# Moving the conditioning projections for both layers out of the prologue and into the last attention group

A Trainium2 kernel in raw Bass, reviewed for correctness before it was run.

## The reference

~~~python
import numpy as np
import jax
import jax.numpy as jnp
def _softmax(x, axis=-1):
    return jax.nn.softmax(x, axis=axis)
def _gelu(x):
    return jax.nn.gelu(x, approximate=True)
def _silu(x):
    return jax.nn.silu(x)
def _sigmoid(x):
    return jax.nn.sigmoid(x)
def _layernorm(x, axis=-1, eps=1e-05):
    m = jnp.mean(x, axis=axis, keepdims=True)
    v = jnp.var(x, axis=axis, keepdims=True)
    return (x - m) / jnp.sqrt(v + eps)
def _scatter_add(tgt, idx, src, axis=0):
    return tgt.at[idx].add(src)
def _segment_sum(src, seg, n):
    return jax.ops.segment_sum(src, seg, n)
kernel_name = 'mk_cond_seq_d2_seqx_r4_2e5cb8'
def setup_inputs(seed: int=0):
    np.random.seed(seed)
    _w = jnp.asarray
    def _rec_inputs():
        import jax
        import jax.numpy as jnp
        _rk = jax.random.key(seed)
        x = 7.22e-05 + 1 * jax.random.normal(jax.random.fold_in(_rk, 1), (2, 1024, 256), jnp.float32)
        _lenS = 1024 - jax.random.randint(jax.random.fold_in(_rk, 7), (2,), 0, max(1, 1024 // 4) + 1, jnp.int32)
        _lenS2 = 1024 - jax.random.randint(jax.random.fold_in(_rk, 8), (2,), 0, max(1, 1024 // 4) + 1, jnp.int32)
        cond_2048 = 0.00386106 + 1.00199 * jax.random.normal(jax.random.fold_in(_rk, 11), (2, 512), jnp.float32)
        _validS = jnp.arange(1024)[None, :] < _lenS[:, None]
        _validS2 = jnp.arange(1024)[None, :] < _lenS2[:, None]
        _causal = jnp.tril(jnp.ones((1024, 1024), dtype=bool))
        mask_BxS_ff1 = jnp.where(jnp.ones((2, 1024), dtype=bool), 1.0, 0.0).astype(jnp.float32)
        mask_BxSx1_fk1 = jnp.where(jnp.ones((2, 1024, 1), dtype=bool), 1.0, 0.0).astype(jnp.float32)
        return (x, cond_2048, mask_BxS_ff1, mask_BxSx1_fk1)
    x, cond_2048, mask_BxS_ff1, mask_BxSx1_fk1 = _rec_inputs()
    def _L0_cond_setup():
        import jax, jax.numpy as jnp
        import numpy as np
        B, T, D, H, TE = (8, 256, 256, 16, 512)
        LN_EPS = 1e-05
        def layer_norm(x, w, b):
            m = jnp.mean(x, axis=-1, keepdims=True)
            v = jnp.var(x, axis=-1, keepdims=True)
            return (x - m) / jnp.sqrt(v + LN_EPS) * w + b
        key = jax.random.key(seed)
        ks = jax.random.split(key, 8)
        s = lambda k, sh: jax.random.normal(k, sh, jnp.float32) * 0.02
        return dict(x=jax.random.normal(ks[0], (B, T, D), jnp.float32), emb=jax.random.normal(ks[1], (B, TE), jnp.float32), src_mask=jnp.ones((B, T), jnp.float32), norm_w=jnp.ones((D,), jnp.float32), norm_b=jnp.zeros((D,), jnp.float32), q_w=s(ks[2], (D, D)), q_b=jnp.zeros((D,), jnp.float32), k_w=s(ks[3], (D, D)), k_b=jnp.zeros((D,), jnp.float32), v_w=s(ks[4], (D, D)), v_b=jnp.zeros((D,), jnp.float32), emb_w=s(ks[5], (TE, 2 * D)), emb_b=jnp.zeros((2 * D,), jnp.float32), sb_norm_w=jnp.ones((D,), jnp.float32), sb_norm_b=jnp.zeros((D,), jnp.float32), out_w=s(ks[6], (D, D)), out_b=jnp.zeros((D,), jnp.float32))
    _L0_cond_all = _L0_cond_setup()
    _L0_cond_in = {k: v for k, v in _L0_cond_all.items() if k in ('norm_w', 'norm_b', 'q_w', 'q_b', 'k_w', 'k_b', 'v_w', 'v_b', 'emb_w', 'emb_b', 'sb_norm_w', 'sb_norm_b', 'out_w', 'out_b')}
    del _L0_cond_all
    def _L1_cond_setup():
        import jax, jax.numpy as jnp
        import numpy as np
        B, T, D, H, TE = (4, 512, 256, 8, 512)
        EPS = 1e-05
        def _ln(x, w, b):
            m = jnp.mean(x, axis=-1, keepdims=True)
            v = jnp.mean((x - m) ** 2, axis=-1, keepdims=True)
            return (x - m) * jax.lax.rsqrt(v + EPS) * w + b
        key = jax.random.key(seed)
        ks = jax.random.split(key, 16)
        s = 0.02
        inp = {'x': jax.random.normal(ks[0], (B, T, D), jnp.float32), 'emb': jax.random.normal(ks[1], (B, TE), jnp.float32), 'src_mask': (jax.random.uniform(ks[2], (B, T, 1)) > 0.2).astype(jnp.float32), 'num_head': H, 'ln_w': jnp.ones((D,), jnp.float32), 'ln_b': jnp.zeros((D,), jnp.float32), 'Wq': jax.random.normal(ks[3], (D, D), jnp.float32) * s, 'bq': jnp.zeros((D,), jnp.float32), 'Wk': jax.random.normal(ks[4], (D, D), jnp.float32) * s, 'bk': jnp.zeros((D,), jnp.float32), 'Wv': jax.random.normal(ks[5], (D, D), jnp.float32) * s, 'bv': jnp.zeros((D,), jnp.float32), 'W_emb': jax.random.normal(ks[6], (TE, 2 * D), jnp.float32) * s, 'b_emb': jnp.zeros((2 * D,), jnp.float32), 'ln2_w': jnp.ones((D,), jnp.float32), 'ln2_b': jnp.zeros((D,), jnp.float32), 'W_out': jax.random.normal(ks[7], (D, D), jnp.float32) * s, 'b_out': jnp.zeros((D,), jnp.float32)}
        return inp
    _L1_cond_all = _L1_cond_setup()
    _L1_cond_in = {k: v for k, v in _L1_cond_all.items() if k in ('ln_w', 'ln_b', 'Wq', 'bq', 'Wk', 'bk', 'Wv', 'bv', 'W_emb', 'b_emb', 'ln2_w', 'ln2_b', 'W_out', 'b_out')}
    del _L1_cond_all
    return {'x': x, 'cond_2048': cond_2048, 'mask_BxS_ff1': mask_BxS_ff1, 'mask_BxSx1_fk1': mask_BxSx1_fk1, 'L0_cond_norm_w': _L0_cond_in['norm_w'], 'L0_cond_norm_b': _L0_cond_in['norm_b'], 'L0_cond_q_w': _L0_cond_in['q_w'], 'L0_cond_q_b': _L0_cond_in['q_b'], 'L0_cond_k_w': _L0_cond_in['k_w'], 'L0_cond_k_b': _L0_cond_in['k_b'], 'L0_cond_v_w': _L0_cond_in['v_w'], 'L0_cond_v_b': _L0_cond_in['v_b'], 'L0_cond_emb_w': _L0_cond_in['emb_w'], 'L0_cond_emb_b': _L0_cond_in['emb_b'], 'L0_cond_sb_norm_w': _L0_cond_in['sb_norm_w'], 'L0_cond_sb_norm_b': _L0_cond_in['sb_norm_b'], 'L0_cond_out_w': _L0_cond_in['out_w'], 'L0_cond_out_b': _L0_cond_in['out_b'], 'L1_cond_ln_w': _L1_cond_in['ln_w'], 'L1_cond_ln_b': _L1_cond_in['ln_b'], 'L1_cond_Wq': _L1_cond_in['Wq'], 'L1_cond_bq': _L1_cond_in['bq'], 'L1_cond_Wk': _L1_cond_in['Wk'], 'L1_cond_bk': _L1_cond_in['bk'], 'L1_cond_Wv': _L1_cond_in['Wv'], 'L1_cond_bv': _L1_cond_in['bv'], 'L1_cond_W_emb': _L1_cond_in['W_emb'], 'L1_cond_b_emb': _L1_cond_in['b_emb'], 'L1_cond_ln2_w': _L1_cond_in['ln2_w'], 'L1_cond_ln2_b': _L1_cond_in['ln2_b'], 'L1_cond_W_out': _L1_cond_in['W_out'], 'L1_cond_b_out': _L1_cond_in['b_out']}
def reference(x, cond_2048, mask_BxS_ff1, mask_BxSx1_fk1, L0_cond_norm_w, L0_cond_norm_b, L0_cond_q_w, L0_cond_q_b, L0_cond_k_w, L0_cond_k_b, L0_cond_v_w, L0_cond_v_b, L0_cond_emb_w, L0_cond_emb_b, L0_cond_sb_norm_w, L0_cond_sb_norm_b, L0_cond_out_w, L0_cond_out_b, L1_cond_ln_w, L1_cond_ln_b, L1_cond_Wq, L1_cond_bq, L1_cond_Wk, L1_cond_bk, L1_cond_Wv, L1_cond_bv, L1_cond_W_emb, L1_cond_b_emb, L1_cond_ln2_w, L1_cond_ln2_b, L1_cond_W_out, L1_cond_b_out):
    import jax
    import jax.numpy as jnp
    def _L0_cond_ref(x, emb, src_mask, norm_w, norm_b, q_w, q_b, k_w, k_b, v_w, v_b, emb_w, emb_b, sb_norm_w, sb_norm_b, out_w, out_b):
        import jax, jax.numpy as jnp
        import numpy as np
        B, T, D, H, TE = (8, 256, 256, 16, 512)
        LN_EPS = 1e-05
        def layer_norm(x, w, b):
            m = jnp.mean(x, axis=-1, keepdims=True)
            v = jnp.var(x, axis=-1, keepdims=True)
            return (x - m) / jnp.sqrt(v + LN_EPS) * w + b
        Bx, Tx, Dx = x.shape
        xn = layer_norm(x, norm_w, norm_b)
        q = (xn @ q_w + q_b).reshape(Bx, Tx, H, -1)
        k = (xn @ k_w + k_b).reshape(Bx, Tx, H, -1)
        att = jnp.einsum('bnhl,bmhl->bnmh', q, k)
        mask = src_mask.reshape(Bx, 1, Tx, 1)
        att = att + (1.0 - mask) * -1000000.0
        att = jax.nn.softmax(att, axis=2)
        v = ((xn @ v_w + v_b) * src_mask[:, :, None]).reshape(Bx, Tx, H, -1)
        y = jnp.einsum('bnmh,bmhl->bnhl', att, v).reshape(Bx, Tx, Dx)
        e = jax.nn.silu(emb) @ emb_w + emb_b
        scale, shift = jnp.split(e[:, None, :], 2, axis=2)
        h = layer_norm(y, sb_norm_w, sb_norm_b) * (1.0 + scale) + shift
        h = jax.nn.silu(h) @ out_w + out_b
        return x + h
    def _L1_cond_ref(x, emb, src_mask, num_head, ln_w, ln_b, Wq, bq, Wk, bk, Wv, bv, W_emb, b_emb, ln2_w, ln2_b, W_out, b_out):
        import jax, jax.numpy as jnp
        import numpy as np
        B, T, D, H, TE = (4, 512, 256, 8, 512)
        EPS = 1e-05
        def _ln(x, w, b):
            m = jnp.mean(x, axis=-1, keepdims=True)
            v = jnp.mean((x - m) ** 2, axis=-1, keepdims=True)
            return (x - m) * jax.lax.rsqrt(v + EPS) * w + b
        b, t, d = x.shape
        h = num_head
        dh = d // h
        xn = _ln(x, ln_w, ln_b)
        q = xn @ Wq + bq
        k = xn @ Wk + bk + (1.0 - src_mask) * -1000000.0
        q = jax.nn.softmax(q.reshape(b, t, h, dh), axis=-1)
        k = jax.nn.softmax(k.reshape(b, t, h, dh), axis=1)
        v = ((xn @ Wv + bv) * src_mask).reshape(b, t, h, dh)
        att = jnp.einsum('bnhd,bnhl->bhdl', k, v)
        y = jnp.einsum('bnhd,bhdl->bnhl', q, att).reshape(b, t, d)
        emb_out = (jax.nn.silu(emb) @ W_emb + b_emb)[:, None, :]
        scale, shift = jnp.split(emb_out, 2, axis=2)
        hh = _ln(y, ln2_w, ln2_b) * (1.0 + scale) + shift
        hh = jax.nn.silu(hh) @ W_out + b_out
        return x + hh
    x = _L0_cond_ref(x, cond_2048, mask_BxS_ff1, L0_cond_norm_w, L0_cond_norm_b, L0_cond_q_w, L0_cond_q_b, L0_cond_k_w, L0_cond_k_b, L0_cond_v_w, L0_cond_v_b, L0_cond_emb_w, L0_cond_emb_b, L0_cond_sb_norm_w, L0_cond_sb_norm_b, L0_cond_out_w, L0_cond_out_b)
    x = _L1_cond_ref(x, cond_2048, mask_BxSx1_fk1, 8, L1_cond_ln_w, L1_cond_ln_b, L1_cond_Wq, L1_cond_bq, L1_cond_Wk, L1_cond_bk, L1_cond_Wv, L1_cond_bv, L1_cond_W_emb, L1_cond_b_emb, L1_cond_ln2_w, L1_cond_ln2_b, L1_cond_W_out, L1_cond_b_out)
    return x
_drawn_inputs = setup_inputs
def setup_inputs(seed=0):
    import zlib
    import numpy as np
    out = dict(_drawn_inputs(seed))
    spreads = {'L0_cond_norm_w': (1.0, 0.6),
     'L0_cond_norm_b': (0.0, 0.1),
     'L0_cond_q_b': (0.0, 0.8),
     'L0_cond_k_b': (0.0, 0.8),
     'L0_cond_v_b': (0.0, 0.1),
     'L0_cond_emb_b': (0.0, 0.1),
     'L0_cond_sb_norm_w': (1.0, 0.2),
     'L0_cond_sb_norm_b': (0.0, 0.318),
     'L0_cond_out_b': (0.0, 0.1),
     'L1_cond_ln_w': (1.0, 0.6),
     'L1_cond_ln_b': (0.0, 0.1),
     'L1_cond_bq': (0.0, 0.8),
     'L1_cond_bk': (0.0, 0.8),
     'L1_cond_bv': (0.0, 0.1),
     'L1_cond_b_emb': (0.0, 0.299),
     'L1_cond_ln2_w': (1.0, 0.2),
     'L1_cond_ln2_b': (0.0, 0.368),
     'L1_cond_b_out': (0.0, 0.1)}
    factors = {'L0_cond_q_w': 2.978, 'L0_cond_k_w': 2.732, 'L1_cond_Wq': 8.0, 'L1_cond_Wk': 8.0}
    for name, (base, spread) in spreads.items():
        noise = np.random.default_rng([zlib.crc32(name.encode()), seed]).standard_normal(out[name].shape)
        drawn = base * np.exp(spread * noise) if base else spread * noise
        out[name] = jnp.asarray(drawn.astype(out[name].dtype))
    for name, factor in factors.items():
        out[name] = (out[name] * factor).astype(out[name].dtype)
    return out
~~~

## The kernel before

This version passed the check below.

Parts that the change does not touch are left out, as marked.

~~~python
from contextlib import ExitStack
import numpy as np
import concourse.bass as bass
from concourse import mybir
def two_layer_conditioned_attention(
    nc: bass.Bass,
    x, cond, mask0, mask1,
    norm_w, norm_b, q_w, q_b, k_w, k_b, v_w, v_b, emb_w, emb_b, sb_norm_w, sb_norm_b, out_w, out_b,
    ln_w, ln_b, Wq, bq, Wk, bk, Wv, bv, W_emb, b_emb, ln2_w, ln2_b, W_out, b_out,
    out,
):
    F32, BF16 = mybir.dt.float32, mybir.dt.bfloat16
    ALU, ACT, AX = mybir.AluOpType, mybir.ActivationFunctionType, mybir.AxisListType
    B, T, D = x.shape
    P = 128
    NT = T // P
    KC = D // P
    HALF = 512
    NH = T // HALF
    H0, H1 = 16, 8
    DH0, DH1 = D // H0, D // H1
    GH = 4
    GC = GH * DH0
    HG = H0 // GH
    G = B * HG
    E = cond.shape[1]
    EC = E // P
    EPS = 1e-5
    BIG = 1e6
    BF16_ONES = float(np.array([0x3F803F80], np.uint32).view(np.float32)[0])
    Q_PART = [0, 0, 0, 1, 1, 2]
    K_PART = [0, 1, 2, 0, 1, 0]
    PARTS = 3
    ROW_MASK = len(Q_PART) * DH0
    ROW_MAX = ROW_MASK + PARTS
    ROWS = ROW_MAX + PARTS
    SLOTS = 3
    UNITS = GH * NT
    MAXES = UNITS * NH
# ... lines 40 to 42 left out
    COL = dict(zip(names, np.concatenate([[0], np.cumsum(sizes)[:-1]]).astype(int).tolist()))
    NV, NV0 = sum(sizes), COL["sb_w"]
    LN_STEPS = 2 * NT + 1
    TURN = (NT // 4) * KC
    RING = 4
    UNITS_A = HG * NH + NT // 2
    STAGES = {"out0": NT // 2, "keys": KC * NH, "queries": NT // 2, "values": NT // 2, "att": KC, "y": NT // 2, "out1": NT // 2}
# ... lines 50 to 55 left out
    LN = {(kind, b): i * B + b for i, kind in enumerate(("in0", "mid0", "in1", "mid1")) for b in range(B)}
    turns_order = [("in0", b) for b in range(B)] + [("mid0", b) for b in range(B)] + [("in1", b) for b in range(B)]
    turns_order += [(kind, b) for b in range(B) for kind in ("kT", "qT")] + [("mid1", b) for b in range(B)]
    TURN_NO = {key: i for i, key in enumerate(turns_order)}
    ctx = ExitStack()
    with ctx:
        def sb(name, shape, dt=F32):
            return ctx.enter_context(nc.sbuf_tensor(name, shape, dt))
        def sem(name):
            return ctx.enter_context(nc.semaphore(name))
# ... lines 66 to 112 left out
        TD = NT * D
# ... lines 114 to 132 left out
        bank = [ctx.enter_context(nc.psum_tensor(f"bank{i}", [P, 2 * HALF], F32)) for i in range(4)]
# ... lines 134 to 155 left out
        mask_rows = nc.dram_tensor("mask_rows", [PARTS, B, T], BF16, kind="Internal").ap()
        part_rows = nc.dram_tensor("part_rows", [G, P, PARTS, T], BF16, kind="Internal").ap()
        max_rows = nc.dram_tensor("max_rows", [PARTS, GH, T], BF16, kind="Internal").ap()
# ... lines 159 to 161 left out
        AHEAD = UNITS // NH
        RING_UNITS = MAXES + 2 + NH
        VALUES_TURNS = 4
        TURNS = NT * (GH * NH + VALUES_TURNS * NH)
        BESIDE_A = 3
# ... lines 167 to 171 left out
        def ring_plan(with_y, with_max, more):
# ... lines 173 to 182 left out
            return plan
        def ring_start(g):
            head = MAXES + 2 + AHEAD
            if isinstance(g, int):
# ... lines 187 to 189 left out
        STACKS = 2 * len(Q_PART) + 1
        @block.sync
        def _(sp):
# ... lines 193 to 219 left out
            def stack(g, slot):
# ... lines 221 to 224 left out
                sp.dma_start(ks[ROW_MASK:ROW_MAX, slot, :, :],
                             mask_rows[:, g // HG, :].unsqueeze(1).to_broadcast([PARTS, GH, T])).then_inc(stack_in, 16)
            def load_max(g, slot):
                sp.wait_ge(cparts_ready, g + 1)
# ... lines 229 to 245 left out
            for i, src in enumerate((emb_w, W_emb)):
                sp.dma_start(embw[:, i], src.rearrange("(e p) c -> p e c", p=P)).then_inc(embw_in, 16)
            for i, src in enumerate((Wq, Wk, Wv, W_out)):
                sp.dma_start(w1[:, i], src.rearrange("(k p) c -> p k c", p=P)).then_inc(late_in, 16)
            load_max(0, 0)
            def serve(g, refill):
                if refill:
                    sp.wait_ge(stack_in, (g + 2) * (16 * STACKS))
                    sp.wait_ge(sT_ready, g * UNITS + 4)
                    stack(g + 2, sp.snap((g + 2) % SLOTS))
                load_max(g + 1, sp.snap((g + 1) % SLOTS) if refill else (g + 1) % SLOTS)
            with sp.Fori(0, G - 2) as g:
                serve(g, True)
            sp.wait_ge(sT_ready, (G - 2) * UNITS + 4)
            sp.dma_start(mrows1, mask1.rearrange("b t o -> (b t o)").partition_broadcast(P)).then_inc(mrows_in, 16)
            serve(G - 2, False)
            for b in range(B):
                for half in range(2):
                    sp.wait_ge(pj_read, RING + stage_start("out1", b) + (half + 1) * NT // 4)
                    at = b * NT + half * NT // 2
                    sp.dma_start(tiles(out)[:, at:at + NT // 2, :], xs[:, at:at + NT // 2, :]).then_inc(stored, 16)
            sp.wait_ge(stored, 2 * B * 16)
        @block.gpsimd
        def _(pool):
# ... lines 270 to 284 left out
            with pool.Fori(0, B) as b:
                for u in range(HG * NH):
                    hg, n = u // NH, u % NH
                    pool.wait_ge(part2_ready, b * (HG * NH) + u + 1)
                    pool.tensor_tensor(parts[:, b * HG + hg, 2, n * HALF:(n + 1) * HALF], rest[:, u % 2, :],
                                       parts[:, b * HG + hg, 1, n * HALF:(n + 1) * HALF], op=ALU.subtract).then_inc(part3_ready, 1)
            pool.wait_ge(wv_in, 16 * 6)
            pool.wait_ge(z_ready, B * NT)
            for b in range(B):
                pool.tensor_tensor(xs[:, b * NT:(b + 1) * NT, :], xs[:, b * NT:(b + 1) * NT, :],
                                   bias_rows[:, 1:2, :].to_broadcast([P, NT, D]), op=ALU.add).then_inc(biased, 1)
            def stage_values(g):
                if not isinstance(g, int):
# ... lines 298 to 304 left out
            for b in range(B):
                pool.wait_ge(z_ready, (LN["in1", b] + 1) * NT)
                pool.tensor_tensor(xs[:, b * NT:(b + 1) * NT, :], xs[:, b * NT:(b + 1) * NT, :],
                                   bias_rows[:, 4:5, :].to_broadcast([P, NT, D]), op=ALU.add).then_inc(biased, 1)
        @block.scalar
        def _(act):
# ... lines 311 to 313 left out
            def scaled(kind, b, A, Bc, func):
                for i in range(TURN):
                    q, kc = i // KC, i % KC
                    act.wait_ge(turn_ready, TURN_NO[kind, b] * TURN + i + 1)
                    act.activation(hT[b][:, kc, q * HALF:(q + 1) * HALF], B8[i], func, scale=A(kc), bias=Bc(kc)).then_inc(turn_read, 1)
            def col(name, i):
                return cols[:, COL[name] + i:COL[name] + i + 1]
            act.wait_ge(cols_ready, 1)
            deviations("in0", 0)
            for b in range(B):
# ... lines 324 to 326 left out
                for u in range(HG * NH):
                    hg, n = u // NH, u % NH
                    dst = parts[:, b * HG + hg, :, n * HALF:(n + 1) * HALF]
                    act.wait_ge(pj_ready, b * UNITS_A + u + 1)
                    act.activation(dst[:, 0, :], B8[4 + u % 4], ACT.Identity, bias=col("qk_b", hg)).then_inc(part1_ready, 1)
                    act.wait_ge(pj_read, RING + b * UNITS_A + u + 1)
                    act.activation(dst[:, 1, :], rest[:, u % 2, :], ACT.Copy).then_inc(part2_ready, 1)
                for i in range(NT):
                    act.wait_ge(pj_read, RING + b * UNITS_A + HG * NH + i // 2 + 1)
                    act.activation(v_all[:, b * HG:(b + 1) * HG, i, :], vtmp[:, i // 2 % 2, i % 2 * D:(i % 2 + 1) * D].rearrange("p (g c) -> p g c", g=HG),
                                   ACT.Copy, scale=col("mask0", b * NT + i)).then_inc(v_ready, 1)
            act.wait_ge(cols_ready, 2)
            act.activation(scond[:, :, :], cols[:, COL["cond"]:COL["cond"] + B * EC], ACT.Silu).then_inc(scond_ready, 1)
            def attend(g, first=False, last_group=False):
                for u in range(UNITS):
                    c, j = u // GH, u % GH
                    act.wait_ge(sT_ready, g * UNITS + u + 1)
                    if j == 0 and c >= 2:
                        act.wait_ge(pv_done, g * NT + c - 1)
# ... lines 346 to 374 left out
            for b in range(B):
# ... lines 376 to 379 left out
                for i in range(TURN):
                    act.wait_ge(turn_ready, TURN_NO["kT", b] * TURN + i + 1)
                    act.activation(kN[b][:, 2 * i:2 * i + 2, :].rearrange("p t d -> p (t d)"), B8[i], ACT.Copy).then_inc(turn_read, 1)
                for i in range(NT):
                    act.wait_ge(pj_read, RING + stage_start("values", b) + i // 2 + 1)
                    act.activation(v1[b][:, i, :], v1[b][:, i, :], ACT.Copy, scale=col("mask1", b * NT + i)).then_inc(v1_ready, 1)
                for i in range(TURN):
                    n, kc = i // KC, i % KC
                    act.wait_ge(turn_ready, TURN_NO["qT", b] * TURN + i + 1)
                    act.activation(qT[b][:, kc, n * HALF:(n + 1) * HALF], B8[i], ACT.Copy).then_inc(turn_read, 1)
            for b in range(B):
                deviations("mid1", b)
# ... lines 392 to 394 left out
        def _(pe):
            def turn_bank(kind, b, i):
                k = TURN_NO[kind, b]
                if k > 0:
                    pe.wait_ge(turn_read, (k - 1) * TURN + i + 1)
                return B8[i]
            def ln_transposes(kind, b, z):
                for i in range(TURN):
# ... lines 403 to 406 left out
                    for t in range(4):
                        last = pe.transpose(o[:, t * P:(t + 1) * P], z[:, 4 * q + t, kc * P:(kc + 1) * P], ident[:, :])
                    last.then_inc(turn_ready, 1)
                pe.wait_ge(turn_read, (TURN_NO[kind, b] + 1) * TURN)
            def product(unit, pieces):
                pe.wait_ge(pj_read, unit + 1)
                for terms in pieces:
                    for i, (o, l, r) in enumerate(terms):
                        last = pe.matmul(o, l, r, start=(i == 0), stop=(i == len(terms) - 1))
                last.then_inc(pj_ready, 1)
            def rows_times(b, w, s, o):
                return [[(o[:, i * D:(i + 1) * D], hT[b][:, kc, (2 * s + i) * P:(2 * s + i + 1) * P], w[:, kc, :]) for kc in range(KC)]
                        for i in range(2)]
            def fill(kind, g, m, slot, at, i, banks=sN):
                o = banks[i % len(banks)]
                if kind == "neg" and m == 1:
                    return
                if not isinstance(at, int) or at + i >= len(banks):
                    pe.wait_ge(sN_read, at + i + 1 - len(banks))
                if kind == "max":
                    r, n = m // NH, m % NH
                    j, qt = r // NT, r % NT
                    pe.matmul(o, qs[0:ROW_MAX, slot, j, qt * P:(qt + 1) * P], ks[0:ROW_MAX, slot, j, n * HALF:(n + 1) * HALF],
                              start=True, stop=True).then_inc(sN_ready, 1)
                elif kind == "y":
                    pe.wait_ge(yT_ready, g + 1)
                    for t in range(4):
                        last = pe.transpose(o[:, t * P:(t + 1) * P], yT[:, (4 * m + t) * P:(4 * m + t + 1) * P], ident[:, :])
                    last.then_inc(sN_ready, 1)
                else:
                    pe.wait_ge(neg_ready, g + 1)
                    pe.transpose(o[0:UNITS, 0:P], negmax[:, :], ident[:, :]).then_inc(sN_ready, 2)
            def values(g, c, n):
                if n == 0:
                    pe.wait_ge(exp_done, g * UNITS + (c + 1) * GH)
                    if c == 0:
                        pe.wait_ge(vs_ready, g + 1)
                        if isinstance(g, int) and g == 0:
                            pe.wait_ge(mod_step, 2)
                        else:
                            pe.wait_ge(yT_ready, g)
                for j in range(GH):
                    last = pe.matmul(acc[32 * j:32 * j + 32, n * HALF:(n + 1) * HALF], vs[:, c, j, :], prob[:, c % 2, j, n * HALF:(n + 1) * HALF],
                                     start=(c == 0), stop=(c == NT - 1), skip_group_check=True)
                if n == NH - 1:
                    last.then_inc(pv_done, 1)
            def attend(g, slots, first=False, last_group=False, more=True):
                at = ring_start(g)
                plan = ring_plan(not first, not last_group, more)
                pe.wait_ge(cmax_in, (g + 1) * 16)
                if not last_group:
                    pe.wait_ge(stack_in, (g + 2) * (16 * STACKS))
                turn = done = 0
                def turns(k):
                    nonlocal turn, done
                    turn += k
                    while done < len(plan) and plan[done][0] * TURNS < turn * RING_UNITS:
                        i, kind, dg, m = plan[done]
                        if kind == "max" and dg == 2 and m == 0:
                            pe.wait_ge(stack_in, (g + 3) * (16 * STACKS))
                        fill(kind, g + dg, m, slots[max(dg, 0)], at, m if last_group else i)
                        done += 1
                for c in range(NT):
                    for j in range(GH):
                        u = c * GH + j
                        if u >= 2 or not first:
                            pe.wait_ge(exp_done, g * UNITS + u - 1)
                        for n in range(NH):
                            last = pe.matmul(sT[u % 2][:, n * HALF:(n + 1) * HALF], ks[0:ROWS, slots[0], j, c * P:(c + 1) * P],
                                             qs[0:ROWS, slots[0], j, n * HALF:(n + 1) * HALF], start=True, stop=True)
                            if n == NH - 1:
                                last.then_inc(sT_ready, 1)
                            turns(1)
                        if c > 0 and j % 2 == 1:
                            turns(VALUES_TURNS // 2)
                            values(g, c - 1, j // 2)
                            turns(VALUES_TURNS // 2)
                        if c == 0 and not first and 1 <= j <= NH:
                            turns(VALUES_TURNS // 2)
                            values(g - 1, NT - 1, j - 1)
                            turns(VALUES_TURNS // 2)
                assert first or turn == TURNS
                turns(TURNS)
                assert done == len(plan)
            pe.wait_ge(vec_in, 16 * 5)
            pe.wait_ge(ident_ready, 2)
            pe.transpose(B8[7][:, 0:NV0], vecs[:, :], ident[0:NV0, 0:NV0]).then_inc(vecT_ready, 1)
            pe.wait_ge(cols_ready, 1)
            for b in range(B):
                ln_transposes("in0", b, zs_in[b])
                if b == 0:
                    pe.wait_ge(w_in, 16 * 2 * KC)
                for u in range(UNITS_A):
                    hg, n, s = u // NH, u % NH, u - HG * NH
                    if b == 0 and s == 0:
                        pe.wait_ge(wv_in, 16 * 6)
                    if s < 0:
                        product(b * UNITS_A + u, [[(B8[4 + u % 4], wqk[:, kc, hg, :], hT[b][:, kc, n * HALF:(n + 1) * HALF]) for kc in range(KC)]])
                    else:
                        product(b * UNITS_A + u, rows_times(b, wv0, s, B8[4 + u % 4]))
                    if b == B - 1:
                        if u == 0:
                            pe.wait_ge(stack_in, 16 * STACKS)
                        for i, kind, g, m in prologue_share(u):
                            fill(kind, g, m, g, 0, i, B8[0:4])
                if b == 0:
                    pe.wait_ge(vec2_in, 16 * 11)
                    pe.transpose(B8[0][:, NV0:NV], vecs2[:, :], ident[0:NV - NV0, 0:NV - NV0]).then_inc(vecT_ready, 1)
                    pe.wait_ge(cols_ready, 2)
            def condition(k):
                if k == 0:
                    pe.wait_ge(pj_read, RING + B * UNITS_A)
                    pe.wait_ge(embw_in, 16 * 2)
                    pe.wait_ge(scond_ready, 1)
                l, oc = k // (2 * KC), k % (2 * KC)
                for e in range(EC):
                    last = pe.matmul(B8[7][:, k * B:(k + 1) * B], embw[:, l, e, oc * P:(oc + 1) * P], scond[:, :, e], start=(e == 0), stop=(e == EC - 1))
                if k == 2 * 2 * KC - 1:
                    last.then_inc(emb_ready, 1)
            columns = 0
            for i, kind, g, m in prologue_rest():
                if (kind, g, m) == ("max", 1, 0):
                    pe.wait_ge(stack_in, 2 * 16 * STACKS)
                fill(kind, g, m, g, 0, i, B8[0:4])
                if len(prologue) - i <= 4 * (2 * 2 * KC - columns) and columns < 2 * 2 * KC:
                    condition(columns)
                    columns += 1
            pe.wait_ge(sN_read, len(prologue))
            attend(0, (0, 1, 2), first=True)
            with pe.Fori(1, G - 2) as g:
                attend(g, (pe.snap(g % SLOTS), pe.snap((g + 1) % SLOTS), pe.snap((g + 2) % SLOTS)))
            attend(G - 2, ((G - 2) % SLOTS, (G - 1) % SLOTS, 0), more=False)
            attend(G - 1, ((G - 1) % SLOTS, 0, 0), last_group=True)
            for n in range(NH):
                values(G - 1, NT - 1, n)
            pe.wait_ge(exp_done, G * UNITS)
            for m in range(NH):
                fill("y", G - 1, m, 0, ring_start(G), m)
            pe.wait_ge(wo_in, 16)
            pe.wait_ge(late_in, 16 * 4)
            pe.wait_ge(sN_read, ring_start(G) + NH)
            def ring(at, i):
                return B8[4 + (at + i) % RING]
            def stage(name, b, w):
                at = stage_start(name, b)
                for s in range(NT // 2):
                    product(at + s, rows_times(b, w, s, ring(at, s)))
            for b in range(B):
                ln_transposes("mid0", b, zs[b])
                stage("out0", b, wo0)
            for b in range(B):
                ln_transposes("in1", b, zs[b])
                at = stage_start("keys", b)
                for u in range(KC * NH):
                    kc, n = u // NH, u % NH
                    product(at + u, [[(ring(at, u), w1[:, 1, i, kc * P:(kc + 1) * P], hT[b][:, i, n * HALF:(n + 1) * HALF]) for i in range(KC)]])
            for b in range(B):
                stage("queries", b, w1[:, 0])
            for b in range(B):
                for i in range(TURN):
                    o = turn_bank("kT", b, i)
                    if i == 0:
                        pe.wait_ge(kexp_ready, (b + 1) * KC)
                    for t in range(2):
                        for kc in range(KC):
                            last = pe.transpose(o[:, (t * KC + kc) * P:(t * KC + kc + 1) * P],
                                                kE[b][:, kc, (2 * i + t) * P:(2 * i + t + 1) * P], ident[:, :])
                    last.then_inc(turn_ready, 1)
                stage("values", b, w1[:, 2])
                for i in range(TURN):
# ... lines 577 to 579 left out
                    for t in range(4):
                        last = pe.transpose(o[:, t * P:(t + 1) * P], q1[b][:, 4 * n + t, kc * P:(kc + 1) * P], ident[:, :])
                    last.then_inc(turn_ready, 1)
            for b in range(B):
                pe.wait_ge(turn_read, (TURN_NO["kT", b] + 1) * TURN)
# ... lines 585 to 588 left out
            for b in range(B):
                pe.wait_ge(turn_read, (TURN_NO["qT", b] + 1) * TURN)
                pe.wait_ge(pj_read, RING + stage_start("att", b) + KC)
                at = stage_start("y", b)
                for s in range(NT // 2):
# ... lines 594 to 599 left out
        def _(dve):
            def layer_norm(kind, b, src, z):
                L = LN[kind, b]
# ... lines 603 to 613 left out
                for t in range(NT):
                    dst = z[:, t, :]
                    s = src(t)
                    if len(s.shape) == 3:
                        dst = dst.rearrange("p (g c) -> p g c", g=HG)
                    dve.tensor_scalar(dst, s, mv[:, b, t, 0:1], rstd[:, b, t:t + 1], op0=ALU.subtract, op1=ALU.mult).then_inc(z_ready, 1)
            dve.memset(negmax[:, 0:1], 0.0).then_inc(pj_read, RING)
            dve.wait_ge(vecT_ready, 1)
            dve.tensor_copy(cols[:, 0:NV0], B8[7][:, 0:NV0]).then_inc(cols_ready, 1)
            def read(kind, g, m, at, i, banks=sN):
                src = banks[i % len(banks)]
                if kind == "neg" and m == 1:
                    return
                if kind == "neg":
                    dve.wait_ge(sN_ready, at + i + 2)
                    if not isinstance(g, int) or g > 0:
                        dve.wait_ge(cmax_out, g * 16)
                    src, base = src[0:UNITS, 0:P], g * 2
                    dve.tensor_copy(cparts[:, 0, :], src).then_inc(csplit_step, 1)
                    dve.wait_ge(csplit_step, base + 1)
                    dve.tensor_tensor(crest[:, 0, :], src, cparts[:, 0, :], op=ALU.subtract).then_inc(sN_read, 2)
                    dve.wait_ge(sN_read, at + i + 2)
                    dve.tensor_copy(cparts[:, 1, :], crest[:, 0, :]).then_inc(csplit_step, 1)
                    dve.wait_ge(csplit_step, base + 2)
                    dve.tensor_tensor(cparts[:, 2, :], crest[:, 0, :], cparts[:, 1, :], op=ALU.subtract).then_inc(cparts_ready, 1)
                    return
                dve.wait_ge(sN_ready, at + i + 1)
                if kind == "max":
                    r, n = m // NH, m % NH
                    dve.tensor_reduce(halfmax[:, r, n:n + 1], src, axis=AX.X, op=ALU.max, negate=True).then_inc(sN_read, 1)
                    if m == MAXES - 1:
                        dve.wait_ge(sN_read, at + i + 1)
                        dve.tensor_reduce(negmax[:, :], halfmax[:, :, :], axis=AX.X, op=ALU.min).then_inc(neg_ready, 1)
                        dve.wait_ge(neg_ready, g + 1)
                else:
                    src = src.rearrange("p (u c) -> p u c", c=32)
                    dve.reciprocal(rden[:, m, :, :], src[:, :, DH0:DH0 + 1]).then_inc(rden_ready, 1)
                    dve.wait_ge(rden_ready, g * NH + m + 1)
                    dve.tensor_tensor(y_all[:, g, 4 * m:4 * m + 4, :].rearrange("p t (j c) -> p (t j) c", c=DH0), src[:, :, 0:DH0],
                                      rden[:, m, :, :].to_broadcast([P, 4 * GH, DH0]), op=ALU.mult).then_inc(sN_read, 1)
            for b in range(B):
                dve.wait_ge(x_in[b], 16)
                layer_norm("in0", b, lambda t: xs[:, b * NT + t, :], zs_in[b])
            dve.wait_ge(mask_in, 16)
            dve.tensor_scalar(mrest[:, 0, :], mrow[:, :], 1.0, BIG, op0=ALU.subtract, op1=ALU.mult).then_inc(msplit_step, 1)
            dve.wait_ge(msplit_step, 1)
            dve.tensor_copy(mparts[:, 0, :], mrest[:, 0, :]).then_inc(msplit_step, 1)
            dve.wait_ge(msplit_step, 2)
            dve.tensor_tensor(mrest[:, 1, :], mrest[:, 0, :], mparts[:, 0, :], op=ALU.subtract).then_inc(msplit_step, 1)
            dve.wait_ge(msplit_step, 3)
            dve.tensor_copy(mparts[:, 1, :], mrest[:, 1, :]).then_inc(msplit_step, 1)
            dve.wait_ge(msplit_step, 4)
            dve.tensor_tensor(mparts[:, 2, :], mrest[:, 1, :], mparts[:, 1, :], op=ALU.subtract).then_inc(mparts_ready, 1)
            for b in range(B):
                def share(u):
                    if b == B - 1:
                        for i, kind, g, m in prologue_share(u):
                            read(kind, g, m, 0, i, B8[0:4])
                for u in range(HG * NH):
                    hg, n = u // NH, u % NH
                    c = COL["qk_b"] + hg
                    dve.wait_ge(part1_ready, b * (HG * NH) + u + 1)
                    if b > 0 or u >= 2:
                        dve.wait_ge(part3_ready, b * (HG * NH) + u - 1)
                    dve.scalar_tensor_tensor(out=rest[:, u % 2, :], in0=B8[4 + u % 4], scalar=cols[:, c:c + 1],
                                             in1=parts[:, b * HG + hg, 0, n * HALF:(n + 1) * HALF],
                                             op0=ALU.add, op1=ALU.subtract).then_inc(pj_read, 1)
                    share(u)
                if b == 0:
                    dve.wait_ge(wv_in, 16 * 6)
                for s in range(NT // 2):
                    u = HG * NH + s
                    dve.wait_ge(pj_ready, b * UNITS_A + u + 1)
                    if b > 0 or s >= 2:
                        dve.wait_ge(v_ready, b * NT + 2 * (s - 1))
                    dve.tensor_tensor(vtmp[:, s % 2, :].rearrange("p (t d) -> p t d", d=D), B8[4 + u % 4].rearrange("p (t d) -> p t d", d=D),
                                      bias_rows[:, 0:1, :].to_broadcast([P, 2, D]), op=ALU.add).then_inc(pj_read, 1)
                    share(u)
                if b == 0:
                    dve.wait_ge(vecT_ready, 2)
                    dve.tensor_copy(cols[:, NV0:NV], B8[0][:, NV0:NV]).then_inc(cols_ready, 1)
            def beside(g, first=False, last_group=False, more=True):
                for i, kind, dg, m in ring_plan(not first, not last_group, more):
                    read(kind, g + dg, m, ring_start(g), i if not last_group else m)
            for i, kind, g, m in prologue_rest():
                read(kind, g, m, 0, i, B8[0:4])
            def by_col(name, n):
                return cols[:, COL[name]:COL[name] + n].unsqueeze(2).to_broadcast([P, n, B])
            dve.wait_ge(emb_ready, 1)
            bank_emb = B8[7][:, 0:2 * 2 * KC * B].rearrange("p (l o b) -> p l o b", l=2, b=B)
            for l in range(2):
                dve.tensor_tensor(emb[:, l], bank_emb[:, l], by_col(f"emb_b{l}", 2 * KC), op=ALU.add).then_inc(mod_step, 1)
            beside(0, first=True)
            with dve.Fori(1, G - 2) as g:
                beside(g)
            beside(G - 2, more=False)
            layer_norm("mid0", 0, lambda t: y_all[:, 0:HG, t, :], zs[0])
            for l, (w, b) in enumerate((("sb_w", "sb_b"), ("ln2_w", "ln2_b"))):
                for mod, name in ((modA, w), (modB, b)):
                    dve.scalar_tensor_tensor(out=mod[:, l], in0=emb[:, l, 0:KC, :], scalar=1.0, in1=by_col(name, KC), op0=ALU.add, op1=ALU.mult).then_inc(mod_step, 1)
            dve.wait_ge(mod_step, 6)
            for l in range(2):
                dve.tensor_tensor(modB[:, l], modB[:, l], emb[:, l, KC:2 * KC, :], op=ALU.add).then_inc(mod_ready, 1)
            beside(G - 1, last_group=True)
            dve.wait_ge(mrows_in, 16)
            dve.tensor_scalar(mrows1, mrows1, 1.0, BIG, op0=ALU.subtract, op1=ALU.mult).then_inc(mrows_ready, 1)
            for m in range(NH):
                read("y", G - 1, m, ring_start(G), m)
            dve.wait_ge(sN_read, ring_start(G) + NH)
            def ring(at, i):
                return B8[4 + (at + i) % RING]
            def pair(o):
                return o.rearrange("p (t d) -> p t d", d=D)
            def add_rows(name, b):
                at = stage_start(name, b)
                for s in range(NT // 2):
                    xt = xs[:, b * NT + 2 * s:b * NT + 2 * s + 2, :]
                    dve.wait_ge(pj_ready, at + s + 1)
                    dve.tensor_tensor(xt, xt, pair(ring(at, s)), op=ALU.add).then_inc(pj_read, 1)
            def add_bias(name, b, dst, row):
                at = stage_start(name, b)
                for s in range(NT // 2):
                    dve.wait_ge(pj_ready, at + s + 1)
                    dve.tensor_tensor(dst[:, 2 * s:2 * s + 2, :], pair(ring(at, s)), bias_rows[:, row:row + 1, :].to_broadcast([P, 2, D]),
                                      op=ALU.add).then_inc(pj_read, 1)
            def by_head(b, small, half):
                t0, t1 = half * NT // 2, (half + 1) * NT // 2
                return (q1[b][:, t0:t1, :].rearrange("p t (h c) -> p (t h) c", c=DH1), small[:, b, t0:t1].rearrange("p t h o -> p (t h) o"))
            dve.wait_ge(biased, B)
            for b in range(B):
                if b > 0:
                    layer_norm("mid0", b, lambda t: y_all[:, b * HG:(b + 1) * HG, t, :], zs[b])
            for b in range(B):
                add_rows("out0", b)
            for b in range(B):
                dve.wait_ge(pj_read, RING + stage_start("out0", b) + NT // 2)
                layer_norm("in1", b, lambda t: xs[:, b * NT + t, :], zs[b])
            dve.wait_ge(mrows_ready, 1)
            for b in range(B):
                at = stage_start("keys", b)
                for u in range(KC * NH):
                    kc, n = u // NH, u % NH
                    c = COL["bk"] + kc
                    dve.wait_ge(pj_ready, at + u + 1)
                    dve.scalar_tensor_tensor(out=kE[b][:, kc, n * HALF:(n + 1) * HALF], in0=ring(at, u), scalar=cols[:, c:c + 1],
                                             in1=mrows1[:, b * T + n * HALF:b * T + (n + 1) * HALF], op0=ALU.add, op1=ALU.add).then_inc(pj_read, 1)
                    if n == NH - 1:
                        dve.wait_ge(pj_read, RING + at + u + 1)
                        dve.tensor_reduce(kmax[:, b, kc:kc + 1], kE[b][:, kc, :], axis=AX.X, op=ALU.max, negate=True).then_inc(kmax_ready, 1)
            for b in range(B):
                add_bias("queries", b, q1[b], 2)
                dve.wait_ge(pj_read, RING + stage_start("queries", b) + NT // 2)
                for half in range(2):
                    rows, mx = by_head(b, qmax, half)
                    dve.tensor_reduce(mx, rows, axis=AX.X, op=ALU.max).then_inc(q_step, 1)
                    dve.wait_ge(q_step, b * 2 + half + 1)
                    dve.tensor_tensor(rows, rows, mx.to_broadcast([P, NT // 2 * H1, DH1]), op=ALU.subtract).then_inc(qsub_ready, 1)
            for b in range(B):
                add_bias("values", b, v1[b], 3)
                for half in range(2):
                    rows, sums = by_head(b, qsum, half)
                    dve.wait_ge(qexp_ready, 2 * b + half + 1)
                    dve.tensor_reduce(sums, rows, axis=AX.X, op=ALU.add).then_inc(q_step, 1)
                dve.wait_ge(q_step, 2 * B + 2 * b + 2)
                dve.reciprocal(rqsum[:, b], qsum[:, b]).then_inc(rq_ready, 1)
                dve.wait_ge(kexp_ready, (b + 1) * KC)
                dve.reciprocal(rksum[:, b, :], ksum[:, b, :]).then_inc(rk_ready, 1)
            for b in range(B):
                dve.wait_ge(rk_ready, b + 1)
                at = stage_start("att", b)
                for kc in range(KC):
                    dve.wait_ge(pj_ready, at + kc + 1)
                    dve.scalar_tensor_tensor(out=att[:, b, kc, :], in0=ring(at, kc)[:, 0:P], scalar=rksum[:, b, kc:kc + 1], in1=blocks[:, :],
                                             op0=ALU.mult, op1=ALU.mult).then_inc(pj_read, 1)
            for b in range(B):
                dve.wait_ge(rq_ready, b + 1)
                at = stage_start("y", b)
                for s in range(NT // 2):
                    dve.wait_ge(pj_ready, at + s + 1)
                    dve.tensor_tensor(q1[b][:, 2 * s:2 * s + 2, :].rearrange("p t (h c) -> p (t h) c", c=DH1), ring(at, s).rearrange("p (h c) -> p h c", c=DH1),
                                      rqsum[:, b, 2 * s:2 * s + 2].rearrange("p t h o -> p (t h) o").to_broadcast([P, 2 * H1, DH1]), op=ALU.mult).then_inc(pj_read, 1)
            for b in range(B):
                dve.wait_ge(pj_read, RING + stage_start("y", b) + NT // 2)
                layer_norm("mid1", b, lambda t: q1[b][:, t, :], zs[b])
            for b in range(B):
                dve.wait_ge(biased, B + b + 1)
                add_rows("out1", b)
_INS = ["x", "cond_2048", "mask_BxS_ff1", "mask_BxSx1_fk1",
# ... lines 802 to 805 left out
def kernel(**inputs):
# ... lines 807 to 810 left out
    for name in _INS:
        a = np.ascontiguousarray(inputs[name])
        arrays[f"in_{name}"] = a
        args.append(nc.dram_tensor(f"in_{name}", a.shape, mybir.dt.from_np(a.dtype), kind="ExternalInput").ap())
    shape = arrays["in_x"].shape
    args.append(nc.dram_tensor("out_x", shape, mybir.dt.float32, kind="ExternalOutput").ap())
# ... lines 817 to 820 left out
~~~

## The change

The two conditioning products, silu(cond) times each layer's embedding weights, are not needed until the modulation after attention, so they need not lengthen the prologue. The change issues them as eight small column products between the score units of the last attention group. They go into PSUM bank `sN[0]`, which has no row-maximum work left by then. VectorE adds the biases and builds `modA` and `modB` in one block after it has read the previous group's outputs, and TensorE waits for that read before it reuses the bank.

~~~diff
--- before.py
+++ after.py
@@ -440,17 +440,25 @@
                 if n == 0:
                     pe.wait_ge(exp_done, g * UNITS + (c + 1) * GH)
                     if c == 0:
                         pe.wait_ge(vs_ready, g + 1)
-                        if isinstance(g, int) and g == 0:
-                            pe.wait_ge(mod_step, 2)
-                        else:
+                        if not isinstance(g, int) or g > 0:
                             pe.wait_ge(yT_ready, g)
                 for j in range(GH):
                     last = pe.matmul(acc[32 * j:32 * j + 32, n * HALF:(n + 1) * HALF], vs[:, c, j, :], prob[:, c % 2, j, n * HALF:(n + 1) * HALF],
                                      start=(c == 0), stop=(c == NT - 1), skip_group_check=True)
                 if n == NH - 1:
                     last.then_inc(pv_done, 1)
+            def condition(k):
+                if k == 0:
+                    pe.wait_ge(sN_read, ring_start(G - 1) + NH)
+                    pe.wait_ge(embw_in, 16 * 2)
+                    pe.wait_ge(scond_ready, 1)
+                l, oc = k // (2 * KC), k % (2 * KC)
+                for e in range(EC):
+                    last = pe.matmul(sN[0][:, k * B:(k + 1) * B], embw[:, l, e, oc * P:(oc + 1) * P], scond[:, :, e], start=(e == 0), stop=(e == EC - 1))
+                if k == 2 * 2 * KC - 1:
+                    last.then_inc(emb_ready, 1)
             def attend(g, slots, first=False, last_group=False, more=True):
                 at = ring_start(g)
                 plan = ring_plan(not first, not last_group, more)
                 pe.wait_ge(cmax_in, (g + 1) * 16)
@@ -484,8 +492,10 @@
                         if c == 0 and not first and 1 <= j <= NH:
                             turns(VALUES_TURNS // 2)
                             values(g - 1, NT - 1, j - 1)
                             turns(VALUES_TURNS // 2)
+                        if last_group and u >= UNITS // 2 and u % 2 == 1:
+                            condition(u // 2 - UNITS // 4)
                 assert first or turn == TURNS
                 turns(TURNS)
                 assert done == len(plan)
             pe.wait_ge(vec_in, 16 * 5)
@@ -512,26 +522,13 @@
                 if b == 0:
                     pe.wait_ge(vec2_in, 16 * 11)
                     pe.transpose(B8[0][:, NV0:NV], vecs2[:, :], ident[0:NV - NV0, 0:NV - NV0]).then_inc(vecT_ready, 1)
                     pe.wait_ge(cols_ready, 2)
-            def condition(k):
-                if k == 0:
-                    pe.wait_ge(pj_read, RING + B * UNITS_A)
-                    pe.wait_ge(embw_in, 16 * 2)
-                    pe.wait_ge(scond_ready, 1)
-                l, oc = k // (2 * KC), k % (2 * KC)
-                for e in range(EC):
-                    last = pe.matmul(B8[7][:, k * B:(k + 1) * B], embw[:, l, e, oc * P:(oc + 1) * P], scond[:, :, e], start=(e == 0), stop=(e == EC - 1))
-                if k == 2 * 2 * KC - 1:
-                    last.then_inc(emb_ready, 1)
-            columns = 0
             for i, kind, g, m in prologue_rest():
                 if (kind, g, m) == ("max", 1, 0):
                     pe.wait_ge(stack_in, 2 * 16 * STACKS)
                 fill(kind, g, m, g, 0, i, B8[0:4])
-                if len(prologue) - i <= 4 * (2 * 2 * KC - columns) and columns < 2 * 2 * KC:
-                    condition(columns)
-                    columns += 1
+            pe.wait_ge(pj_read, RING + B * UNITS_A)
             pe.wait_ge(sN_read, len(prologue))
             attend(0, (0, 1, 2), first=True)
             with pe.Fori(1, G - 2) as g:
                 attend(g, (pe.snap(g % SLOTS), pe.snap((g + 1) % SLOTS), pe.snap((g + 2) % SLOTS)))
@@ -539,8 +536,9 @@
             attend(G - 1, ((G - 1) % SLOTS, 0, 0), last_group=True)
             for n in range(NH):
                 values(G - 1, NT - 1, n)
             pe.wait_ge(exp_done, G * UNITS)
+            pe.wait_ge(mod_step, 2)
             for m in range(NH):
                 fill("y", G - 1, m, 0, ring_start(G), m)
             pe.wait_ge(wo_in, 16)
             pe.wait_ge(late_in, 16 * 4)
@@ -696,28 +694,28 @@
                 for i, kind, dg, m in ring_plan(not first, not last_group, more):
                     read(kind, g + dg, m, ring_start(g), i if not last_group else m)
             for i, kind, g, m in prologue_rest():
                 read(kind, g, m, 0, i, B8[0:4])
-            def by_col(name, n):
-                return cols[:, COL[name]:COL[name] + n].unsqueeze(2).to_broadcast([P, n, B])
-            dve.wait_ge(emb_ready, 1)
-            bank_emb = B8[7][:, 0:2 * 2 * KC * B].rearrange("p (l o b) -> p l o b", l=2, b=B)
-            for l in range(2):
-                dve.tensor_tensor(emb[:, l], bank_emb[:, l], by_col(f"emb_b{l}", 2 * KC), op=ALU.add).then_inc(mod_step, 1)
             beside(0, first=True)
             with dve.Fori(1, G - 2) as g:
                 beside(g)
             beside(G - 2, more=False)
             layer_norm("mid0", 0, lambda t: y_all[:, 0:HG, t, :], zs[0])
+            beside(G - 1, last_group=True)
+            dve.wait_ge(mrows_in, 16)
+            dve.tensor_scalar(mrows1, mrows1, 1.0, BIG, op0=ALU.subtract, op1=ALU.mult).then_inc(mrows_ready, 1)
+            def by_col(name, n):
+                return cols[:, COL[name]:COL[name] + n].unsqueeze(2).to_broadcast([P, n, B])
+            dve.wait_ge(emb_ready, 1)
+            bank_emb = sN[0][:, 0:2 * 2 * KC * B].rearrange("p (l o b) -> p l o b", l=2, b=B)
+            for l in range(2):
+                dve.tensor_tensor(emb[:, l], bank_emb[:, l], by_col(f"emb_b{l}", 2 * KC), op=ALU.add).then_inc(mod_step, 1)
             for l, (w, b) in enumerate((("sb_w", "sb_b"), ("ln2_w", "ln2_b"))):
                 for mod, name in ((modA, w), (modB, b)):
                     dve.scalar_tensor_tensor(out=mod[:, l], in0=emb[:, l, 0:KC, :], scalar=1.0, in1=by_col(name, KC), op0=ALU.add, op1=ALU.mult).then_inc(mod_step, 1)
             dve.wait_ge(mod_step, 6)
             for l in range(2):
                 dve.tensor_tensor(modB[:, l], modB[:, l], emb[:, l, KC:2 * KC, :], op=ALU.add).then_inc(mod_ready, 1)
-            beside(G - 1, last_group=True)
-            dve.wait_ge(mrows_in, 16)
-            dve.tensor_scalar(mrows1, mrows1, 1.0, BIG, op0=ALU.subtract, op1=ALU.mult).then_inc(mrows_ready, 1)
             for m in range(NH):
                 read("y", G - 1, m, ring_start(G), m)
             dve.wait_ge(sN_read, ring_start(G) + NH)
             def ring(at, i):
~~~

## The check

The check is the build for the chip, then a run in the instruction-level simulator with its race detector on. The run must end, and the outputs must be finite and agree with the reference within bounds. The ways it can end:

A. it passes
B. a data race: two accesses to the same memory (SBUF, PSUM or DRAM) that nothing orders, a PSUM bank conflict among them
C. a semaphore race: a wait that different increments can meet, or an increment or clear that is not ordered with a wait and can change what the wait sees
D. deadlock or hang: instructions wait on each other for ever, whether the build finds the cycle, the simulator stops, or the run times out
E. NaN or inf turns up in an output or on the way
F. wrong values: finite, but they differ from the reference by more than the check allows
G. a read of memory that was never written or still holds another tile's data, or an access out of bounds
H. the build refuses the kernel: no space, an operand or instruction that the hardware rules do not allow, or a check of the builder such as low-precision accumulation
I. the chip stops the program with an error

## The review, before the run

**Constants.** T=1024, NT=8, GH=4, UNITS=32, NH=2, KC=2, G=8, EC=4. `condition` has 2·2·KC = 8 columns. The new call runs for odd u from 17 to 31, so `u // 2 - UNITS // 4` gives 0 to 7. Each column is issued once, and `emb_ready` rises once, at k=7. The counts match.

**PSUM bank `sN[0]`.** In the last group it first takes the y transpose of group G-2, which VectorE reads with `sN_read`. `condition(0)` waits for `ring_start(G - 1) + NH`, so both y reads are finished before the first product. VectorE reads the bank after `emb_ready`. TensorE waits for `mod_step` 2 before `fill("y", G - 1, ...)` overwrites it. Each column's four-step accumulation closes before the next `start`, so clearing the bank's written-bits harms nothing. Safe.

**Banks at the start of attention.** The old `mod_step` wait in `values` protected B8[7]. Nothing reads that bank late any more. `pe.wait_ge(pj_read, RING + B * UNITS_A)`, formerly inside `condition(0)`, now stands before `attend(0)` and covers B8[4..7]. The `sN_read` wait covers B8[0..3]. Safe.

**Deadlock.** `condition(0)` must follow both y fills in TensorE's program. At u=17 the turn count is 4·16 + 4 + 4 = 72, so ring entries with index up to 38 of 68 have been issued. `ring_plan` is not shown. If its y entries stood later than 38, TensorE would wait on fills it has not issued. They become possible early in the group, so a low index is likely. VectorE reads these y tiles before waiting for `emb_ready`, and TensorE waits for `mod_step` only after issuing all columns. No cycle is visible.

**`embw`, `scond`.** Both now live until the last group. `layer_norm("mid0", 0, ..., zs[0])` and the y writes now come before the reads of `embw`. If the unseen layout overlays `embw` with one of those, that is a new conflict. This stays open.

**`emb` on VectorE: least trusted.** Both writes are
`dve.tensor_tensor(emb[:, l], bank_emb[:, l], ...).then_inc(mod_step, 1)`.
The next VectorE instruction is
`dve.scalar_tensor_tensor(out=mod[:, l], in0=emb[:, l, 0:KC, :], ...)`.
It reads `emb` with no wait in between. The first VectorE wait on `mod_step` is for 6, after all four readers.

Before the change the same pair was ordered indirectly. VectorE raised `mod_step` to 2, and TensorE waited for it in `values(0, 0, 0)`. Later `sN_ready` increments from TensorE were then awaited by VectorE inside `beside`. Bringing writer and reader together removes that chain. TensorE's new `mod_step` wait sends nothing back to VectorE before the reads.

Program order on VectorE does not supply the edge. The Trainium skill's VectorE page says the pipeline drain does not make a same-engine read-after-write safe without a semaphore. The kernel follows this elsewhere: `msplit_step`, `csplit_step`, `rden_ready` and `q_step` all separate VectorE writers from VectorE readers. A `dve.wait_ge(mod_step, 2)` is missing here. The race detector should report `emb`, written by the bias add and read by the modulation.

**Later modulation steps.** `dve.wait_ge(mod_step, 6)` orders the `modB` update after its writers, and it also covers `emb[:, l, KC:]`. `mod_ready` still comes from the last two adds. Safe.

**Shapes and numerics.** The bank view keeps 16 columns as (l, o, b), the same layout as before. Dtypes and arithmetic are unchanged.

Chances: A 6%, B 82%, C 2%, D 6%, E 1%, F 1%, G 1%, H 1%, I 0%.

Forecast: B

## The result

The version failed with a data race.

~~~text
RaceCondition: Single-core race (core 0)
READ(emb) without proper synchronization with prior op WRITE(emb) which is DVE instruction #692, but this READ is only synchronized with DVE instructions through #690.
Prior Instruction I-4598 : DVE TensorTensor wait:S[emb_ready]>=1 out=[dt.float32@emb_set:[[16, 128], [1, 8]]] in=[dt.float32@bank2_set:[[1024, 128], [1, 8]], dt.float32@cols_set+28:[[70, 128], [1, 4], [0, 2]]] op=AluOpType.add  update:S[mod_step]++1
Current Instruction I-4600 : DVE TensorScalarPtr out=[dt.float32@modA_set:[[8, 128], [1, 4]]] in=[dt.float32@emb_set:[[16, 128], [1, 4]], 1, dt.float32@cols_set+24:[[70, 128], [1, 2], [0, 2]]] op0=AluOpType.add reverse0=False op1=AluOpType.mult reverse1=False apply_transpose=False is_tensor_scalar_addr=False is_scalar_tensor_tensor=True is_tensor_tensor_scan=False negate_second_output=False  update:S[mod_step]++1
~~~

## The repair

A later version passed the same check. Against the failing version:

~~~diff
--- before.py
+++ after.py
@@ -703,18 +703,19 @@
             beside(G - 1, last_group=True)
             dve.wait_ge(mrows_in, 16)
             dve.tensor_scalar(mrows1, mrows1, 1.0, BIG, op0=ALU.subtract, op1=ALU.mult).then_inc(mrows_ready, 1)
             def by_col(name, n):
                 return cols[:, COL[name]:COL[name] + n].unsqueeze(2).to_broadcast([P, n, B])
             dve.wait_ge(emb_ready, 1)
             bank_emb = sN[0][:, 0:2 * 2 * KC * B].rearrange("p (l o b) -> p l o b", l=2, b=B)
             for l in range(2):
                 dve.tensor_tensor(emb[:, l], bank_emb[:, l], by_col(f"emb_b{l}", 2 * KC), op=ALU.add).then_inc(mod_step, 1)
+            dve.wait_ge(mod_step, 2)
             for l, (w, b) in enumerate((("sb_w", "sb_b"), ("ln2_w", "ln2_b"))):
                 for mod, name in ((modA, w), (modB, b)):
                     dve.scalar_tensor_tensor(out=mod[:, l], in0=emb[:, l, 0:KC, :], scalar=1.0, in1=by_col(name, KC), op0=ALU.add, op1=ALU.mult).then_inc(mod_step, 1)
             dve.wait_ge(mod_step, 6)
             for l in range(2):
                 dve.tensor_tensor(modB[:, l], modB[:, l], emb[:, l, KC:2 * KC, :], op=ALU.add).then_inc(mod_ready, 1)
             for m in range(NH):
                 read("y", G - 1, m, ring_start(G), m)
             dve.wait_ge(sN_read, ring_start(G) + NH)
~~~

## Why

**The fault.** The change puts the writer of `emb` directly before its readers in VectorE's program and leaves no wait between them. The writers are the two trips of

`dve.tensor_tensor(emb[:, l], bank_emb[:, l], by_col(f"emb_b{l}", 2 * KC), op=ALU.add).then_inc(mod_step, 1)`

The readers come straight after the second trip:

`dve.scalar_tensor_tensor(out=mod[:, l], in0=emb[:, l, 0:KC, :], ...)`

The first VectorE wait on `mod_step` is `dve.wait_ge(mod_step, 6)`. It stands after all four of these readers.

**The message.** I-4598 is a TensorTensor add that waits for `emb_ready`, writes `emb_set` from its start and raises `mod_step`. That is the add of trip l=0. I-4600 writes `modA_set` from its start and reads four elements per partition from the start of `emb_set`. That is the first modulation, l=0 with `modA`. The detector finds I-4600 ordered only after VectorE instructions up to #690, while the write is #692.

The boundary at #690 fits the code. VectorE's last wait before both instructions is `dve.wait_ge(emb_ready, 1)`. TensorE raises `emb_ready` after `pe.wait_ge(sN_read, ring_start(G - 1) + NH)`, so VectorE learns back that its own y reads in the last group have finished. The `mrows1` operation lies between those reads and the add. If numbers are counted one per VectorE instruction, it is #691 and the last y read is #690. `ring_plan` is left out, so this placing is an inference.

**Why the earlier version passed.** The same adds raised `mod_step` before `beside(0, first=True)`. TensorE waited for 2 in `values(0, 0, 0)`. VectorE then waited on later `sN_ready` increments from TensorE, long before the modulations. One edge therefore went through TensorE and back. In the failing version TensorE waits for `mod_step` 2 only after the last `attend`. The `sN_ready` increments after that wait are met by VectorE in `read("y", G - 1, ...)`, which comes after the modulations.

**The repair.** The whole repair is one line, `dve.wait_ge(mod_step, 2)`, between the adds and the modulations. In the code shown only the two adds and the four modulations raise `mod_step`. The modulations stand behind the new wait, so a value of 2 means that both adds have finished. This is a real completion edge for all four readers, l=1 included, so it cures the fault and does not merely silence the check. The later `modB` update reads `emb[:, l, KC:2 * KC, :]` and was already behind the wait for 6.

The relocation of the products is not itself at fault: `condition` in the last group, the use of `sN[0]`, the added `pj_read` wait and TensorE's `mod_step` wait all stay unchanged in the version that passed. The doubts about a deadlock in the y fills and about an overlay of `embw` are closed by the same run.

**Not settled.** The message shown names one pair. Whether the detector would also have named the other three readers is not run.

## On a chip

The Trainium skill's VectorE page says that a same-engine read-after-write without a semaphore is not safe and reports stale reads measured on trn2, but also that one intervening VectorE instruction removed them. Here the code puts at least one VectorE instruction between each add and its first reader, so those measurements point to correct values, though without any guarantee. Nothing shown ran this kernel on a chip.

## The review in hindsight

The review was right in letter, buffer and pair of instructions, and it named the missing line, `dve.wait_ge(mod_step, 2)`.

The deciding step was to ask how the pair had been ordered before the move. It followed `mod_step` to TensorE's wait in `values(0, 0, 0)` and back through `sN_ready`. It then saw that "Bringing writer and reader together removes that chain". It also checked that TensorE's new `mod_step` wait "sends nothing back to VectorE before the reads", which rules out the one replacement edge the change seems to offer.

One point was left out. The review rightly cites the rule that the pipeline drain does not protect a same-engine read. It leaves out that the same page reports one intervening VectorE instruction as enough in the measured cases. The l=1 add stands between the l=0 add and the first reader, so the argument shows a missing ordering edge more firmly than it shows stale data on a chip. The forecast is not affected, since the check includes the race detector.

The deadlock and overlay doubts rested on lines left out above, and the later passing run closed them.

## What to carry to other kernels

When a block of code is moved, list the semaphore chains that ran through its old place, not only the waits inside it. A writer and reader on one engine may have been ordered only by a round trip through another engine, and placing them side by side can remove that order. For every VectorE result read by a later VectorE instruction, find the wait or explicit drain that covers the writer, the wait direct or carried back through another engine, and that stands before the first reader. A later wait, such as the one for 6 here, protects only what follows it.
